# A change to a kernel

A Trainium2 kernel in raw Bass. Each change is traced through the code before it is run; then its result is given, and at the end why.

## The inputs

The reference program's inputs, by name, type and shape:

~~~text
x: float32 [8, 2048, 64]
adj: int32 [2048, 2048]
L0_gnn_W_w: float32 [64, 64]
L0_gnn_W_b: float32 [64]
L0_gnn_a: float32 [128, 2048]
L1_gnn_Wh: float32 [4, 64, 64]
L1_gnn_bh: float32 [4, 64]
L1_gnn_Wo: float32 [64, 256]
L1_gnn_bo: float32 [64]
L1_gnn_gamma: float32 [64]
L1_gnn_beta: float32 [64]
~~~

## The kernel

This version passes the check below. Parts that the changes do not touch are left out, as marked.

~~~python
from contextlib import ExitStack, contextmanager
import concourse.bass as bass
from concourse import mybir
ALU = mybir.AluOpType
ACT = mybir.ActivationFunctionType
AX = mybir.AxisListType
F32 = mybir.dt.float32
F16 = mybir.dt.float16
BF16 = mybir.dt.bfloat16
I32 = mybir.dt.int32
U32 = mybir.dt.uint32
P = 128
B, N, D = 8, 2048, 64
H = 4
NT = N // P
BD = B * D
BANK = 512
SCALE = 32768.0
MASKED_SCORE = 1e16
EPS = 1e-5
LAYER1 = B * H
INSTANCES = LAYER1 + B
OPERAND_DMAS = 6
# ... lines 24 to 29 stand in the diff
    with ctx:
        def sb(name, shape, dt):
            return ctx.enter_context(nc.sbuf_tensor(name, shape, dt))
        def dram(name, shape, dt):
            return nc.dram_tensor(name, shape, dt, kind="Internal").ap()
        made = {}
        def sem(name):
            if name not in made:
                made[name] = ctx.enter_context(nc.semaphore(name))
            return made[name]
        hT_d = dram("hT_d", [INSTANCES * P, N], F16)
        h_d = dram("h_d", [P, INSTANCES, NT * P], F16)
        z_d = dram("z_d", [P, LAYER1, NT * P], F16)
        mask = sb("mask", [P, NT * N], BF16)
        xs = sb("xs", [P, B * NT * D], F32)
        x_btc = xs[:, :].rearrange("p (b t c) -> p b t c", b=B, t=NT)
        ident = sb("ident", [P, P], F32)
# ... lines 47 to 51 left out
        bh_rows = sb("bh_rows", [P, H, D], F32)
# ... lines 53 to 56 left out
        operands = sb("operands", [P, 3, 2, N], F16)
        q_head = operands[:, 0]
        q_tail = operands[:, 1]
        k_both = operands[:, 2]
        v_parts = sb("v_parts", [P, 2, NT * P], F16)
        scores = sb("scores", [P, 2, N], F32)
        probs = sb("probs", [P, 2, N], F32)
        probsT = sb("probsT", [P, 2, 2, 4, BANK], F16)
        probsT_hi, probsT_lo = probsT[:, 0], probsT[:, 1]
        mask_slot = sb("mask_slot", [P, 2, N], BF16)
        outs = sb("outs", [P, 2, NT * D], F32)
        scratch = sb("scratch", [P, NT * D], F32)
        z_parts = scratch[:, :].bitcast(F16)
        neg_max0 = sb("neg_max0", [P, 2], F32)
        neg_max = sb("neg_max", [P, 2], F32)
        row_sum = sb("row_sum", [P, 2, NT], F32)
        row_inv = sb("row_inv", [P, 2, NT], F32)
# ... lines 74 to 77 left out
        a_in = v_parts[:, :, :].rearrange("p u n -> p (u n)").bitcast(F32)
        work = probsT[:, 0].rearrange("p a k n -> p (a k n)").bitcast(F32).rearrange("p (k n) -> p k n", k=4)
        work2 = outs[:, :, :].rearrange("p u n -> p (u n)").rearrange("p (k n) -> p k n", k=4)
        h32 = mask_slot[:, :, :].rearrange("p u n -> p (u n)").bitcast(F32)
        aT = probsT[:, 1].rearrange("p a k n -> p (a k n)").bitcast(F32).rearrange("p (t f) -> p t f", t=NT)
        a_work = (work, h32.rearrange("p (k n) -> p k n", k=4))
# ... lines 84 to 89 stand in the diff
            return ap.rearrange("p (b c) -> p b c", c=D)
        def attention(first, last, eng, step, peeled=2):
            def apart(instance, parity, tiles, fresh):
                for t in tiles:
                    def tile(lag, t=t):
# ... lines 95 to 108 stand in the diff
            with strided(eng, first, last - 2, 2) as i:
                for k in range(2):
                    body(i + k + 1, 1 - k)
# ... lines 112 to 118 stand in the diff
                yield i * by
        def col(ap, i, w=1):
            return ap[:, i * w:(i + 1) * w] if isinstance(i, int) else ap[:, bass.ts(i, w)]
        def gate(eng, name):
            eng.sem_inc(sem(f"{name}_gate"), 1)
        def since(eng, s, n):
            if not (isinstance(n, int) and n <= 0):
                eng.wait_ge(s, n)
# ... lines 127 to 136 left out
        def h_parts(u):
            return stage16(probs, u, 0, H * G * P)
# ... lines 139 to 142 left out
        def outs_free(eng, instance):
            since(eng, sem("outs_taken"), instance - 1)
        def units(eng, step):
            step(0, 0)
            step(1, 1)
            with strided(eng, 2, UNITS - 2, 2) as k:
                for u in range(2):
                    step(k + u, u)
            step(UNITS - 2, 0)
            step(UNITS - 1, 1)
        def within(k):
# ... lines 154 to 159 stand in the diff
            return parts.rearrange("p (h s k d) -> p s h k d", h=H, s=G, k=2)[:, :, :, part, :]
        def tile_part(u, part):
            return h_parts(u)[:, 0:G * P].rearrange("p (s k d) -> p s k d", s=G, k=2)[:, :, part, :]
        def stores(k, u):
            return (k - u) * 8
# ... lines 165 to 168 left out
        def finish(eng, c, u, half, name):
# ... lines 170 to 173 left out
            inverses = row_inv[:, u, half * (NT // 2):(half + 1) * (NT // 2)]
# ... lines 175 to 182 left out
            def then(instruction):
                steps.append(1)
                instruction.then_inc(sem(f"{name}_step"), 1)
                eng.wait_ge(sem(f"{name}_step"), len(steps) if last else c * FINISH_STEPS + len(steps))
# ... lines 187 to 223 left out
                eng.sem_inc(sem("outs_taken"), 1)
# ... lines 225 to 228 left out
        def _(sp):
# ... lines 230 to 236 left out
            sp.dma_start(bh_rows[:, :, :].rearrange("p h d -> p (h d)"),
                         bh.rearrange("h d -> (h d)").rearrange("(o n) -> o n", o=1).to_broadcast([P, H * D])).then_inc(sem("weights_loaded"), 16)
            sp.dma_start(a_in, a).then_inc(sem("weights_loaded"), 16)
            for k, row in enumerate((b0, bo, gamma, beta)):
                sp.dma_start(rows[:, k, :], row.rearrange("(o c) -> o c", o=1).to_broadcast([P, D])).then_inc(sem("weights_loaded"), 16)
            def load_adj(t, u):
                sp.dma_start(adj_slot[:, u, :],
                             adj.rearrange("(p t) m -> p (t m)", t=NT)[:, bass.ts(t, N)]).then_inc(sem(f"adj_loaded{u}"), 16)
# ... lines 245 to 253 left out
            for lo, hi in ((0, 112), (112, 127)):
                sp.dma_start(shifted[lo + 1:hi + 1, 0:BD], h_hi[lo:hi, (NT - 1) * BD:NT * BD]).then_inc(sem("shifted_in"), 16)
                sp.dma_start(shifted[lo + 1:hi + 1, BD:2 * BD], h_lo[lo:hi, (NT - 1) * BD:NT * BD]).then_inc(sem("shifted_in"), 16)
            with sp.Fori(0, B) as b:
# ... lines 258 to 266 stand in the diff
                                 hT_parts(u).rearrange("p (h n) -> p h n", h=H)).then_inc(sem(f"hT_stored{u}"), 16)
            for u in range(2):
                sp.wait_ge(sem(f"h_stored{u}"), 8 * UNITS)
                sp.wait_ge(sem(f"hT_stored{u}"), 8 * UNITS)
            def load_part(i, parity, k):
                s = sem(f"operands{parity}")
                if k == 5:
                    sp.dma_start(v_parts[:, parity, :], h_d[:, i, :] if isinstance(i, int) else h_d[:, bass.ds(i, 1), :]).then_inc(s, 16)
                    return
                to, half, part, rows_ = ((q_head, 0, 0, D), (q_tail, 0, 1, D), (k_both, 0, 0, P), (q_head, 1, 0, D), (q_tail, 1, 1, D))[k]
                at = i * P + part * D
                sp.dma_start(to[half * D:half * D + rows_, parity, :],
                             hT_d[at:at + rows_, :] if isinstance(i, int) else hT_d[bass.ds(at, rows_), :]).then_inc(s, 16)
            for i in range(2):
                for k in range(OPERAND_DMAS):
                    load_part(i, i, k)
            def step(g, u, instance, t, parity, tile):
# ... lines 284 to 303 stand in the diff
                             z_d[:, b * H:(b + 1) * H, j * G * P:(j + 1) * G * P] if isinstance(b, int) else
                             z_d[:, bass.ts(b, H), j * G * P:(j + 1) * G * P]).then_inc(sem(f"z_in{j % 2}"), 16)
            load_z(0, 0)
            load_z(0, 1)
            def serve_units(b, last):
                for j in range(NT // G):
# ... lines 310 to 315 left out
                    sp.dma_start(h_d[:, LAYER1 + b, j * G * P:(j + 1) * G * P] if isinstance(b, int) else
                                 h_d[:, bass.ds(b + LAYER1, 1), j * G * P:(j + 1) * G * P],
                                 h_parts(u)[:, 0:G * P]).then_inc(sem(f"h2_stored{u}"), 16)
# ... lines 319 to 324 left out
            serve_units(B - 1, True)
            for u in range(2):
                sp.wait_ge(sem(f"h2_stored{u}"), 8 * UNITS)
                sp.wait_ge(sem(f"h2T_stored{u}"), 8 * UNITS)
# ... lines 329 to 336 stand in the diff
        @block.gpsimd
        def _(pool):
            pool.memset(ident[:, :], 0.0).then_inc(sem("pool_const"), 1)
            pool.memset(node_on[:, :], 1.0).then_inc(sem("pool_const"), 1)
# ... lines 341 to 348 left out
            pool.tensor_copy(ident16[:, :], ident[:, :]).then_inc(sem("pool_const"), 1)
            pool.tensor_copy(ident_h[:, :], ident[:, :]).then_inc(sem("pool_const"), 1)
            pool.wait_ge(sem("x_loaded"), 16 * B)
# ... lines 352 to 356 left out
            with strided(pool, 0, NT, 2) as i:
                for v in range(2):
# ... lines 359 to 361 left out
                    pool.tensor_tensor(small[:, 3, w], small[:, 2, w], half_neg[:, 0:B], ALU.pow).then_inc(sem("a_rstd"), 1)
            pool.wait_ge(sem("x1_done"), NT)
            def part_step(k, u):
                since(pool, sem("p1_xT"), k - 1)
                gate(pool, "pool")
                x1 = col(xs, k, G * D).rearrange("p (s c) -> p s c", s=G)
                pool.tensor_copy(x_parts(u)[:, :, 0, :], x1).then_inc(sem("x1_hi"), 1)
# ... lines 369 to 411 stand in the diff
            pool.wait_ge(sem("z_stored"), 16 * LAYER1)
            with strided(pool, 0, B - 2, 2) as b:
                for u in range(2):
                    for half in range(2):
                        half_batch(b + u, u, half)
# ... lines 417 to 422 left out
            pool.wait_ge(sem("out_stored"), 16 * (2 * B - 1))
        @block.tensor
        def _(pe):
# ... lines 426 to 460 left out
            with strided(pe, 0, NT // 4, 2) as sweep:
                for u in range(2):
                    pe.wait_ge(sem("neigh_free"), 4 * (sweep + u) + 4)
                    pe.wait_ge(sem("mask_made"), 1)
                    def products(t, hi, lo, start, stop):
                        for j in range(4):
                            m = mask[:, bass.ds(t * N + (sweep + u) * (4 * P) + j * P, P)]
                            pe.matmul(ps[:, 4 * u + j, :], m, hi, start=start, stop=False)
                            last = pe.matmul(ps[:, 4 * u + j, :], m, lo, start=False, stop=stop)
                        return last
# ... lines 471 to 477 left out
            def turn_x1(k, u):
                since(pe, sem("x1_lo"), k + 1)
                since(pe, sem("p1_xT_copied"), k - 1)
# ... lines 481 to 484 left out
            def turn_h(k, u):
                pe.wait_ge(sem("p1_lo"), k + 1)
                since(pe, sem("p1_hT_a"), k)
                since(pe, sem("p1_hT_b"), k)
# ... lines 489 to 491 left out
            def p1_step(k, u):
                pe.wait_ge(sem("p1_xT_copied"), k + 1)
                since(pe, sem("p1_lo"), k - 1)
                for s in range(G):
                    o = ps[:, 2 + 2 * u + s // 2, (s % 2) * H * D:(s % 2 + 1) * H * D]
                    for part in range(2):
                        last = pe.matmul(o, xT_parts(u)[:, s * P:(s + 1) * P], w16[:, 0, part, :], start=(part == 0), stop=(part == 1))
                last.then_inc(sem("p1_h"), 1)
                if within(k + 1):
                    turn_x1(k + 1, 1 - u)
                if within(k - 1):
                    turn_h(k - 1, 1 - u)
            pe.wait_ge(sem("x1_done"), NT)
            turn_x1(0, 0)
            units(pe, p1_step)
# ... lines 507 to 529 stand in the diff
                        w, v, v_tail = slice(j * P, (j + 1) * P), slice(c * P, c * P + D), slice(c * P + D, (c + 1) * P)
                        hi, lo = probsT_hi[:, slot, q, w], probsT_lo[:, slot, q, w]
                        pe.matmul(ps[:, 7, 0:D], hi, v_parts[:, held, v], start=(c == 0), stop=False)
                        pe.matmul(ps[:, 7, 0:D], hi, v_parts[:, held, v_tail], start=False, stop=False)
                        last = pe.matmul(ps[:, 7, 0:D], lo, v_parts[:, held, v], start=False, stop=(c == NT - 1))
                    return last
                if t is not None:
                    if isinstance(t, int) and t == 0:
# ... lines 538 to 564 stand in the diff
                since(pe, sem("p2_zT_b"), k - 1)
                for c in range(H * G):
                    last = pe.transpose(banks16(2 * u, 2)[:, c * P:(c + 1) * P], z_in(u)[:, c * P:(c + 1) * P], ident_h[:, :])
                last.then_inc(sem("p2_zT"), 1)
            def turn_h2(k, u):
                pe.wait_ge(sem("p2_lo"), k + 1)
                since(pe, sem("p2_hT"), k - 1)
# ... lines 572 to 574 left out
            def p2_step(k, u):
                pe.wait_ge(sem("p2_zT_a"), k + 1)
                pe.wait_ge(sem("p2_zT_b"), k + 1)
                since(pe, sem("p2_lo"), k - 1)
# ... lines 579 to 594 left out
        def _(act):
# ... lines 596 to 598 left out
            with strided(act, 0, NT, 2) as t:
                for u in range(2):
# ... lines 601 to 604 left out
                    act.activation(h_hi[:, bass.ts(t + u, BD)], h32[:, u * BD:(u + 1) * BD], ACT.Copy,
                                   scale=node_on[:, bass.ds(t + u, 1)]).then_inc(sem("hi_made"), 1)
            act.wait_ge(sem("hsum_ready"), 1)
            act.copy(hsum[:, :], ps[:, 4, :]).then_inc(sem("hsum_copied"), 1)
# ... lines 609 to 612 left out
            def copy_xT(k, u):
                act.wait_ge(sem("p1_xT"), k + 1)
                since(act, sem("p1_h"), k - 1)
                act.copy(xT_parts(u), banks16(u, 1)[:, 0:G * P]).then_inc(sem("p1_xT_copied"), 1)
            def copy_hT(k, u):
                act.wait_ge(sem("p1_hT"), k + 1)
                since(act, sem(f"hT_stored{u}"), stores(k, u))
                act.copy(hT_parts(u)[:, 0:2 * G * P], banks16(6, 1)).then_inc(sem("p1_hT_a"), 1)
            def p1_step(k, u):
                act.wait_ge(sem("p1_h"), k + 1)
                since(act, sem("p1_hT"), k - 1)
                since(act, sem(f"h_stored{u}"), stores(k, u))
                act.copy(by_tiles(h_parts(u), 0), products(u)).then_inc(sem("p1_hi"), 1)
                if within(k + 1):
                    copy_xT(k + 1, 1 - u)
                if within(k - 1):
                    copy_hT(k - 1, 1 - u)
            copy_xT(0, 0)
            units(act, p1_step)
            copy_hT(UNITS - 1, 1)
            def step(g, u, instance, t, parity, tile):
                if isinstance(t, int) and t == 2:
# ... lines 635 to 659 stand in the diff
                act.copy(zT_parts(u)[:, 0:2 * G * P], banks16(2 * u, 1)).then_inc(sem("p2_zT_a"), 1)
            def p2_step(k, u):
                act.wait_ge(sem("p2_h"), k + 1)
                since(act, sem("p2_turned"), k - 1)
                since(act, sem(f"h2_stored{u}"), stores(k, u))
                act.copy(tile_part(u, 0), ps[:, 4 + u, 0:G * D].rearrange("p (s d) -> p s d", s=G)).then_inc(sem("p2_hi"), 1)
# ... lines 666 to 669 left out
            def copy_h2T(k, u):
                act.wait_ge(sem("p2_turned"), k + 1)
                since(act, sem(f"h2T_stored{u}"), stores(k, u))
# ... lines 673 to 678 left out
        def _(dve):
# ... lines 680 to 684 left out
            for k in range(2):
                dve.tensor_copy(w0T2[k * D:(k + 1) * D, k * D:(k + 1) * D], ps[0:D, 0, 0:D]).then_inc(sem("weights_copied"), 1)
# ... lines 687 to 716 left out
            with strided(dve, 0, NT, 8) as i0:
                for j in range(0, 8, 2):
# ... lines 719 to 742 left out
                    for v, i, w, sm in both:
                        dve.wait_ge(sem("a_y"), i + 1)
                        dve.tensor_reduce(sm[:, 0, :], pair(w[:, 1, :]), AX.X, ALU.add).then_inc(sem("a_mean"), 1)
                    for v, i, w, sm in both:
                        dve.wait_ge(sem("a_mean"), i + 1)
                        dve.scalar_tensor_tensor(pair(w[:, 2, :]), over(sm[:, 0, :]), -1.0 / D, pair(w[:, 1, :]),
                                                 ALU.mult, ALU.add).then_inc(sem("a_centred"), 1)
                    for v, i, w, sm in both:
                        dve.wait_ge(sem("a_squared"), i + 1)
                        dve.tensor_reduce(sm[:, 2, :], pair(w[:, 3, :]), AX.X, ALU.add).then_inc(sem("a_ssq"), 1)
                    for v, i, w, sm in both:
                        dve.wait_ge(sem("a_ssq"), i + 1)
                        dve.tensor_scalar(sm[:, 2, :], sm[:, 2, :], 1.0 / D, EPS, ALU.mult, ALU.add).then_inc(sem("a_var"), 1)
                    for v, i, w, sm in both:
                        dve.wait_ge(sem("a_rstd"), i + 1)
                        dve.wait_ge(sem("a_centred"), i + 1)
                        dve.tensor_tensor(x_btc[:, :, i, :], pair(w[:, 2, :]), over(sm[:, 3, :]), ALU.mult).then_inc(sem("x1_done"), 1)
            with dve.Fori(0, NT) as t:
# ... lines 761 to 763 left out
                m = mask[:, bass.ts(t, N)]
                dve.tensor_scalar(m, m, -1.0, MASKED_SCORE, ALU.add, ALU.mult).then_inc(sem("mask_ready"), 1)
            def copy_hT(k, u):
                dve.wait_ge(sem("p1_hT"), k + 1)
                since(dve, sem(f"hT_stored{u}"), stores(k, u))
# ... lines 769 to 774 stand in the diff
            units(dve, p1_step)
# ... lines 776 to 797 stand in the diff
                    remainder(3, u, g - 1)
                if t is not None:
                    masked(1)
                if tile(1):
                    for q in range(3):
                        remainder(q, 1 - u, g)
                if isinstance(t, int) and t == 1:
# ... lines 805 to 813 stand in the diff
                dve.tensor_copy(zT_parts(u)[:, 2 * G * P:4 * G * P], banks16(2 * u + 1, 1)).then_inc(sem("p2_zT_b"), 1)
            def p2_step(k, u):
                dve.wait_ge(sem("p2_hi"), k + 1)
                dve.tensor_tensor(tile_part(u, 1), ps[:, 4 + u, 0:G * D].rearrange("p (s d) -> p s d", s=G), tile_part(u, 0),
                                  ALU.subtract).then_inc(sem("p2_lo"), 1)
                if within(k + 1):
                    copy_zT(k + 1, 1 - u)
# ... lines 821 to 828 stand in the diff
        'L1_gnn_gamma', 'L1_gnn_beta']
def kernel(**inputs):
    import numpy as _np
    import concourse.bacc as _bacc
# ... lines 833 to 844 left out
~~~

## The check

Each version is built for the chip and then run in the instruction-level simulator with its race detector on. The run must end, and the outputs must be finite and agree with the reference within bounds. A version can fail by a data race, a semaphore race, a deadlock, NaN or inf, wrong values, a read of memory that it has not written, or a refusal by the build. The simulator fills memory that was never written with NaN and refuses most reads of bytes that still belong to an earlier tile.

## Change 1, to the kernel above

~~~diff
--- before.py
+++ after.py
@@ -24,6 +24,7 @@
 G = 4
 UNITS = B * NT // G
 FINISH_STEPS = 42
+FLUSH = 5
 HALF = NT // 2 * D
 def build(nc, x, adj, w0, b0, a, wh, bh, wo, bo, gamma, beta, out):
     ctx = ExitStack()
@@ -84,6 +85,11 @@
         w_nat = scratch[:, 0:7 * D]
         small = sb("small", [P, 4, NT], F32)
         stats = sb("stats", [P, 3, NT // 2], F32)
+        turned = probsT[:, :, :, :, :].rearrange("p a b k n -> p a (b k n)")
+        full = turned[:, :, 0:3 * 2 * BANK].bitcast(F32).rearrange("p u (k n) -> p u k n", k=3)
+        lead = turned[:, :, 0:3 * 2 * BANK].bitcast(BF16).rearrange("p u (k n w) -> p u k n w", k=3, w=2)[:, :, :, :, 1]
+        last_hi = turned[:, :, 3 * 2 * BANK:3 * 2 * BANK + BANK]
+        rest = mask_slot[:, :, :].bitcast(F16).rearrange("p u (k n) -> p u k n", k=4)
         ps = ctx.enter_context(nc.psum_tensor("ps", [P, 8, BANK], F32))
         block = ctx.enter_context(nc.Block())
         def pair(ap):
@@ -95,14 +101,14 @@
                         if t >= lag:
                             return parity, t - lag
                         return None if fresh else (1 - parity, NT + t - lag)
-                    step(instance * NT + t, t % 2, instance, t, parity, tile)
+                    step((instance - LAYER1) * NT + t, t % 2, instance, t, parity, tile)
             def head(instance, parity, fresh=False):
                 apart(instance, parity, range(2), fresh)
             def body(instance, parity, fresh=False):
                 apart(instance, parity, range(2, peeled), fresh)
                 with strided(eng, peeled, NT, 2) as t:
                     for u in range(2):
-                        step(instance * NT + t + u, u, instance, t + u, parity, lambda lag: (parity, t + u - lag))
+                        step((instance - LAYER1) * NT + t + u, u, instance, t + u, parity, lambda lag: (parity, t + u - lag))
             head(first, 0, True)
             body(first, 0, True)
             head(first + 1, 1)
@@ -112,7 +118,22 @@
                     head(i + k + 2, k)
             body(last - 1, 1)
             for t in range(NT, NT + 3):
-                step((last - 1) * NT + t, t % 2, last - 1, None, 1, lambda lag: (1, t - lag) if t - lag < NT else None)
+                step((last - 1 - LAYER1) * NT + t, t % 2, last - 1, None, 1, lambda lag: (1, t - lag) if t - lag < NT else None)
+        def unrolled(eng, step):
+            def run(i, p, fresh=False):
+                for t in range(NT):
+                    def back(lag, t=t):
+                        if t >= lag:
+                            return i, p, t - lag
+                        return None if fresh else (i - 1, 1 - p, NT + t - lag)
+                    step(i * NT + t, i, t, p, back)
+            run(0, 0, True)
+            with eng.Fori(0, LAYER1 // 2 - 1) as r:
+                run(r * 2 + 1, 1)
+                run(r * 2 + 2, 0)
+            run(LAYER1 - 1, 1)
+            for t in range(NT, NT + FLUSH):
+                step((LAYER1 - 1) * NT + t, LAYER1, t, 0, lambda lag: (LAYER1 - 1, 1, t - lag) if t - lag < NT else None)
         @contextmanager
         def strided(eng, first, end, by):
             with eng.Fori(first // by, end // by) as i:
@@ -154,6 +175,15 @@
             return not isinstance(k, int) or 0 <= k < UNITS
         ones16 = k_both[:, 1, 0:P]
         TURN_BANK = (4, 5, 6, 5)
+        BANK_OF = ((4, 5, 6, 4), (6, 5, 4, 6))
+        MIDDLE = (5, 4)
+        PLACE = ((0, 1, 2), (0, 2, 1))
+        def out_slot(tt):
+            return ps[:, 7, tt % 8 * D:(tt % 8 + 1) * D]
+        def value_sum(u):
+            return scores[:, u, N // 2:N]
+        def value_parts(u):
+            return outs[:, u, :].bitcast(F16)
         def products(u):
             return ps[:, 2 + 2 * u:4 + 2 * u, :].rearrange("p a n -> p (a n)").rearrange("p (s h d) -> p s h d", s=G, h=H)
         def by_tiles(parts, part):
@@ -258,9 +288,9 @@
                 for j in range(NT // G):
                     u = j % 2
                     k = b * (NT // G) + j
-                    sp.wait_ge(sem("p1_lo"), k + 1)
+                    sp.wait_ge(sem("p1_value_lo"), k + 1)
                     sp.dma_start(h_d[:, bass.ts(b, H), j * G * P:(j + 1) * G * P],
-                                 h_parts(u).rearrange("p (h n) -> p h n", h=H)).then_inc(sem(f"h_stored{u}"), 16)
+                                 value_parts(u).rearrange("p (h n) -> p h n", h=H)).then_inc(sem(f"h_stored{u}"), 16)
                     sp.wait_ge(sem("p1_hT_a"), k + 1)
                     sp.wait_ge(sem("p1_hT_b"), k + 1)
                     sp.dma_start(hT_d[bass.ts(b, H * P), j * G * P:(j + 1) * G * P].rearrange("(h q) n -> q h n", h=H),
@@ -284,20 +314,31 @@
                 if t is None:
                     return
                 if not (isinstance(g, int) and g == 0):
-                    sp.wait_ge(sem("masked1"), g)
+                    sp.wait_ge(sem("l2_masked1"), g)
                     gate(sp, "sp")
                 sp.dma_start(mask_slot[:, 1 - u, :], col(mask, (t + 1) % NT, N)).then_inc(sem(f"mask_staged{1 - u}"), 16)
                 k = t - 2 if isinstance(t, int) else OPERAND_DMAS
                 if 0 <= k < OPERAND_DMAS and more(instance):
                     if k == 0:
-                        sp.wait_ge(sem("weighed"), instance * NT)
+                        sp.wait_ge(sem("l2_weighed"), instance * NT)
                         gate(sp, "sp")
                     load_part(instance + 1, 1 - parity, k)
             def more(instance):
                 return not isinstance(instance, int) or instance not in (0, LAYER1 - 1, LAYER1, INSTANCES - 1)
-            sp.wait_ge(sem("mask_ready"), NT)
-            sp.dma_start(mask_slot[:, 0, :], mask[:, 0:N]).then_inc(sem("mask_staged0"), 16)
-            attention(0, LAYER1, sp, step, 2 + OPERAND_DMAS)
+            def store_z(i):
+                sp.wait_ge(sem("outs_taken"), i + 1)
+                gate(sp, "sp")
+                sp.dma_start(z_d[:, i, :] if isinstance(i, int) else z_d[:, bass.ds(i, 1), :], z_parts).then_inc(sem("z_stored"), 16)
+            def layer1_step(g, i, t, p, back):
+                if t == 3 and not isinstance(i, int):
+                    sp.wait_ge(sem("weighed"), i * NT)
+                    gate(sp, "sp")
+                    for k in range(OPERAND_DMAS):
+                        load_part(i + 1, 1 - p, k)
+                if t == 5 and not (isinstance(i, int) and i == 0):
+                    store_z(i - 1)
+            unrolled(sp, layer1_step)
+            store_z(LAYER1 - 1)
             sp.wait_ge(sem("z_stored"), 16 * LAYER1)
             def load_z(b, j):
                 sp.dma_start(z_in(j % 2).rearrange("p (h n) -> p h n", h=H),
@@ -329,8 +370,9 @@
             for i in range(2):
                 for k in range(OPERAND_DMAS):
                     load_part(LAYER1 + i, i, k)
+            sp.dma_start(mask_slot[:, 0, :], mask[:, 0:N]).then_inc(sem("mask_staged0"), 16)
             attention(LAYER1, INSTANCES, sp, step, 2 + OPERAND_DMAS)
-            sp.wait_ge(sem("mask_staged0"), 16 * (INSTANCES * NT // 2 + 1))
+            sp.wait_ge(sem("mask_staged0"), 16 * (B * NT // 2 + 1))
             sp.wait_ge(sem("last_done"), 1)
             sp.dma_start(half_out(B - 1, 1), half_x1(2 * B - 1)).then_inc(sem("last_stored"), 16)
             sp.wait_ge(sem("last_stored"), 16)
@@ -369,43 +411,62 @@
                 pool.wait_ge(sem("x1_hi"), k + 1)
                 gate(pool, "pool")
                 pool.tensor_tensor(x_parts(u)[:, :, 1, :], x1, x_parts(u)[:, :, 0, :], ALU.subtract).then_inc(sem("x1_lo"), 1)
-            units(pool, part_step)
-            with pool.Fori(0, B) as b:
-                for h in range(H):
-                    i = b * H + h
-                    z = outs[:, h % 2, :]
-                    zv = z.rearrange("p (t d) -> p t d", t=NT)
-                    parts = z_parts.rearrange("p (t k d) -> p t k d", t=NT, k=2)
-                    pool.wait_ge(sem("out_copied"), (i + 1) * NT)
+            def value_step(k, u):
+                pool.wait_ge(sem("p1_value"), k + 1)
+                gate(pool, "pool")
+                since(pool, sem(f"h_stored{u}"), stores(k, u))
+                gate(pool, "pool")
+                v = value_sum(u).rearrange("p (s h d) -> p s h d", s=G, h=H)
+                pool.tensor_copy(by_tiles(value_parts(u), 0), v).then_inc(sem("p1_value_hi"), 1)
+                pool.wait_ge(sem("p1_value_hi"), k + 1)
+                gate(pool, "pool")
+                pool.tensor_tensor(by_tiles(value_parts(u), 1), v, by_tiles(value_parts(u), 0), ALU.subtract).then_inc(sem("p1_value_lo"), 1)
+            def p1_step(k, u):
+                part_step(k, u)
+                if within(k - 2):
+                    value_step(k - 2, u)
+            units(pool, p1_step)
+            value_step(UNITS - 2, 0)
+            value_step(UNITS - 1, 1)
+            def remainder(q, place, u, g, source):
+                pool.wait_ge(sem(source), g - 1)
+                gate(pool, "pool")
+                if q == 0:
+                    since(pool, sem("weighed"), g - 3)
                     gate(pool, "pool")
-                    pool.wait_ge(sem("inverse"), (i + 1) * NT)
+                pool.tensor_tensor(rest[:, u, q, :], full[:, u, place, :], lead[:, u, place, :], ALU.subtract).then_inc(sem(f"part_lo{q}"), 1)
+            def split_z(i, p, k):
+                n = i * 4 + k + 1
+                z = outs[:, p, k * 4 * D:(k + 1) * 4 * D].rearrange("p (t d) -> p t d", t=4)
+                parts = z_parts.rearrange("p (t k d) -> p t k d", t=NT, k=2)[:, k * 4:(k + 1) * 4]
+                inverses = row_inv[:, p, k * 4:(k + 1) * 4].rearrange("p (t o) -> p t o", o=1).to_broadcast([P, 4, D])
+                pool.wait_ge(sem("z_leaky"), n)
+                gate(pool, "pool")
+                pool.wait_ge(sem("inverse"), n)
+                gate(pool, "pool")
+                pool.tensor_tensor(z, z, inverses, ALU.mult).then_inc(sem("z_scaled"), 1)
+                pool.wait_ge(sem("z_scaled"), n)
+                gate(pool, "pool")
+                if k == 0:
+                    since(pool, sem("z_stored"), i * 16)
                     gate(pool, "pool")
-                    pool.tensor_tensor(zv, zv, row_inv[:, h % 2, :].rearrange("p (t o) -> p t o", o=1).to_broadcast([P, NT, D]),
-                                       ALU.mult).then_inc(sem("z_scaled"), 1)
-                    pool.wait_ge(sem("z_scaled"), i + 1)
-                    gate(pool, "pool")
-                    pool.tensor_tensor(zv, zv, bh_rows[:, h:h + 1, :].to_broadcast([P, NT, D]), ALU.add).then_inc(sem("z_biased"), 1)
-                    pool.wait_ge(sem("z_biased"), i + 1)
-                    gate(pool, "pool")
-                    pool.wait_ge(sem("z_stored"), i * 16)
-                    gate(pool, "pool")
-                    pool.tensor_scalar(scratch[:, :], z, 0.0, -0.8, ALU.min, ALU.mult).then_inc(sem("z_less"), 1)
-                    pool.wait_ge(sem("z_less"), i + 1)
-                    gate(pool, "pool")
-                    pool.tensor_tensor(z, z, scratch[:, :], ALU.add).then_inc(sem("z_leaky"), 1)
-                    pool.wait_ge(sem("z_leaky"), i + 1)
-                    gate(pool, "pool")
-                    pool.tensor_copy(parts[:, :, 0, :], zv).then_inc(sem("z_hi"), 1)
-                    pool.wait_ge(sem("z_hi"), i + 1)
-                    gate(pool, "pool")
-                    pool.tensor_tensor(parts[:, :, 1, :], zv, parts[:, :, 0, :], ALU.subtract).then_inc(sem("outs_taken"), 1)
-                    pool.wait_ge(sem("outs_taken"), i + 1)
-                    gate(pool, "pool")
-                    pool.dma_start(z_d[:, bass.ds(i, 1), :], z_parts).then_inc(sem("z_stored"), 16)
+                pool.tensor_copy(parts[:, :, 0, :], z).then_inc(sem("z_hi"), 1)
+                pool.wait_ge(sem("z_hi"), n)
+                gate(pool, "pool")
+                pool.tensor_tensor(parts[:, :, 1, :], z, parts[:, :, 0, :], ALU.subtract).then_inc(sem("outs_taken" if k == 3 else "z_lo"), 1)
+            def layer1_step(g, i, t, p, back):
+                u = t % 2
+                if back(2):
+                    remainder(0, 0, u, g, "first_copied")
+                    remainder(1, PLACE[u][1], u, g, "mid_copied")
+                    remainder(2, PLACE[u][2], u, g, "mid_copied")
+                if back(5) and back(5)[2] % 4 == 3:
+                    split_z(back(5)[0], back(5)[1], back(5)[2] // 4)
+            unrolled(pool, layer1_step)
             def half_batch(b, u, half):
                 c = 2 * b + half
-                pool.wait_ge(sem("out_copied"), (b + LAYER1) * NT + (half + 1) * (NT // 2))
-                pool.wait_ge(sem("inverse"), (b + LAYER1) * NT + (half + 1) * (NT // 2))
+                pool.wait_ge(sem("l2_out_copied"), b * NT + (half + 1) * (NT // 2))
+                pool.wait_ge(sem("l2_inverse"), b * NT + (half + 1) * (NT // 2))
                 gate(pool, "pool")
                 finish(pool, c, u, half, "f")
                 pool.dma_start(half_out(b, half), half_x1(c)).then_inc(sem("out_stored"), 16)
@@ -507,23 +568,23 @@
             turn_h(UNITS - 1, 1)
             def step(g, u, instance, t, parity, tile):
                 def half(c):
-                    since(pe, sem(f"masked{c}"), g)
+                    since(pe, sem(f"l2_masked{c}"), g)
                     for q in range(2):
                         o = ps[:, 2 * c + q, :]
                         w = slice((2 * c + q) * BANK, (2 * c + q + 1) * BANK)
                         k = col(k_both[:, parity], t, P)
                         pe.matmul(o, k, q_head[:, parity, w], start=True, stop=False)
                         last = pe.matmul(o, k, q_tail[:, parity, w], start=False, stop=True)
-                    last.then_inc(sem(f"scores{c}"), 1)
+                    last.then_inc(sem(f"l2_scores{c}"), 1)
                 new, old = tile(1), tile(2)
                 def turn(q, slot):
                     for j in range(4):
                         c = 4 * q + j
                         last = pe.matmul(ps[:, TURN_BANK[q], j * P:(j + 1) * P], probs[:, slot, c * P:(c + 1) * P], ident[:, :],
                                          start=(j == 0), stop=(j == 3), is_transpose=True, skip_group_check=True)
-                    last.then_inc(sem(f"turned{q}"), 1)
+                    last.then_inc(sem(f"l2_turned{q}"), 1)
                 def weigh(q, lag):
-                    pe.wait_ge(sem(f"part_lo{q}"), g - lag + 1)
+                    pe.wait_ge(sem(f"l2_part_lo{q}"), g - lag + 1)
                     slot, held = (u - lag) % 2, tile(lag)[0]
                     for j in range(4):
                         c = 4 * q + j
@@ -538,27 +599,73 @@
                         pe.wait_ge(sem(f"operands{parity}"), (instance - parity) * (8 * OPERAND_DMAS) + 16 * OPERAND_DMAS)
                     half(0)
                 if old:
-                    pe.wait_ge(sem("part_lo1"), g - 1)
+                    pe.wait_ge(sem("l2_part_lo1"), g - 1)
                     turn(3, u)
                 if t is not None:
                     half(1)
                 if new:
-                    pe.wait_ge(sem("exp_done"), g)
-                    since(pe, sem("part_lo0"), g - 1)
+                    pe.wait_ge(sem("l2_exp_done"), g)
+                    since(pe, sem("l2_part_lo0"), g - 1)
                     turn(0, 1 - u)
                 if tile(3):
                     weigh(2, 3)
-                    weigh(3, 3).then_inc(sem("weighed"), 1)
+                    weigh(3, 3).then_inc(sem("l2_weighed"), 1)
                 if new:
-                    since(pe, sem("part_lo3"), g - 1)
+                    since(pe, sem("l2_part_lo3"), g - 1)
                     turn(1, 1 - u)
-                    since(pe, sem("part_lo2"), g - 1)
+                    since(pe, sem("l2_part_lo2"), g - 1)
                     turn(2, 1 - u)
                 if old:
-                    since(pe, sem("out_copied"), g - 2)
+                    since(pe, sem("l2_out_copied"), g - 2)
                     weigh(0, 2)
                     weigh(1, 2)
-            attention(0, LAYER1, pe, step, 4)
+            def layer1_step(g, i, t, p, back):
+                u = t % 2
+                live = t < NT
+                turning = back(2)
+                if live and t == 0:
+                    pe.wait_ge(sem(f"operands{p}"), (i - p) * (8 * OPERAND_DMAS) + 16 * OPERAND_DMAS)
+                for b in range(4):
+                    c = b // 2
+                    if live and b % 2 == 0:
+                        since(pe, sem(f"masked{c}"), g)
+                    if turning and b == 0:
+                        pe.wait_ge(sem("exp_done"), g - 1)
+                        since(pe, sem("mid_copied"), g - 2)
+                    if turning and b == 2:
+                        since(pe, sem("part_lo3"), g - 2)
+                    if turning and b == 3:
+                        pe.wait_ge(sem("first_copied"), g - 1)
+                    for j in range(4):
+                        if live:
+                            at = b * BANK + j // 2 * (BANK // 2)
+                            w = slice(at, at + BANK // 2)
+                            o = ps[:, b, j // 2 * (BANK // 2):(j // 2 + 1) * (BANK // 2)]
+                            rows_ = (q_head, q_tail)[j % 2]
+                            scored = pe.matmul(o, k_both[:, p, t * P:(t + 1) * P], rows_[:, p, w], start=(j % 2 == 0), stop=(j % 2 == 1))
+                            if j == 3 and b % 2 == 1:
+                                scored.then_inc(sem(f"scores{c}"), 1)
+                        if turning:
+                            key = (4 * b + j) * P
+                            flipped = pe.matmul(ps[:, BANK_OF[u][b], j * P:(j + 1) * P], probs[:, u, key:key + P], ident[:, :],
+                                                start=(j == 0), stop=(j == 3), is_transpose=True, skip_group_check=True)
+                            if j == 3:
+                                flipped.then_inc(sem(f"turned{b}"), 1)
+                if back(3):
+                    old, held, tt = back(3)
+                    if tt % 4 == 0:
+                        since(pe, sem("out_copied"), old * 4 + tt // 4 - 1)
+                    for q in range(4):
+                        pe.wait_ge(sem(f"part_lo{q}"), g - 2)
+                        for j in range(4):
+                            w, c = slice(j * P, (j + 1) * P), 4 * q + j
+                            v, v_tail = slice(c * P, c * P + D), slice(c * P + D, (c + 1) * P)
+                            hi = last_hi[:, 1 - u, w] if q == 3 else lead[:, 1 - u, PLACE[1 - u][q], w]
+                            pe.matmul(out_slot(tt), hi, v_parts[:, held, v], start=(c == 0), stop=False)
+                            pe.matmul(out_slot(tt), hi, v_parts[:, held, v_tail], start=False, stop=False)
+                            added = pe.matmul(out_slot(tt), rest[:, 1 - u, q, w], v_parts[:, held, v], start=False, stop=(c == NT - 1))
+                    added.then_inc(sem("weighed"), 1)
+            unrolled(pe, layer1_step)
             def turn_z(k, u):
                 pe.wait_ge(sem(f"z_in{u}"), (k - u) * 8 + 16)
                 since(pe, sem("p2_zT_a"), k - 1)
@@ -635,25 +742,47 @@
                     outs_free(act, instance)
                 if tile(1):
                     old, tt = tile(1)
-                    act.wait_ge(sem("masked1"), g)
-                    since(act, sem("turned3"), g - 2)
+                    act.wait_ge(sem("l2_masked1"), g)
+                    since(act, sem("l2_turned3"), g - 2)
                     act.activation(probs[:, 1 - u, :], scores[:, 1 - u, :], ACT.Exp, bias=neg_max[:, 1 - u:2 - u], scale=-1.0,
-                                   accum_out=col(row_sum[:, old], tt)).then_inc(sem("exp_done"), 1)
+                                   accum_out=col(row_sum[:, old], tt)).then_inc(sem("l2_exp_done"), 1)
                 def head(q, slot, n):
-                    act.wait_ge(sem(f"turned{q}"), n)
-                    act.activation(probsT_hi[:, slot, q, :], ps[:, TURN_BANK[q], :], ACT.Copy, scale=SCALE).then_inc(sem(f"part_hi{q}"), 1)
+                    act.wait_ge(sem(f"l2_turned{q}"), n)
+                    act.activation(probsT_hi[:, slot, q, :], ps[:, TURN_BANK[q], :], ACT.Copy, scale=SCALE).then_inc(sem(f"l2_part_hi{q}"), 1)
                 if tile(2):
                     head(3, u, g - 1)
                 if tile(1):
                     head(0, 1 - u, g)
                 if tile(3):
                     old, tt = tile(3)
-                    act.wait_ge(sem("weighed"), g - 2)
-                    act.activation(col(outs[:, old], tt, D), ps[:, 7, 0:D], ACT.Copy, scale=1.0 / SCALE).then_inc(sem("out_copied"), 1)
+                    act.wait_ge(sem("l2_weighed"), g - 2)
+                    act.activation(col(outs[:, old], tt, D), ps[:, 7, 0:D], ACT.Copy, scale=1.0 / SCALE).then_inc(sem("l2_out_copied"), 1)
                 if tile(1):
                     head(1, 1 - u, g)
                     head(2, 1 - u, g)
-            attention(0, LAYER1, act, step, 4)
+            def layer1_step(g, i, t, p, back):
+                u = t % 2
+                if back(1):
+                    old, held, tt = back(1)
+                    act.wait_ge(sem("masked1"), g)
+                    since(act, sem("turned3"), g - 2)
+                    act.activation(probs[:, 1 - u, :], scores[:, 1 - u, :], ACT.Exp, bias=neg_max[:, 1 - u:2 - u], scale=-1.0,
+                                   accum_out=row_sum[:, held, tt:tt + 1]).then_inc(sem("exp_done"), 1)
+                if back(4) and back(4)[2] % 4 == 3:
+                    old, held, tt = back(4)
+                    k = tt // 4
+                    act.wait_ge(sem("weighed"), g - 3)
+                    if k == 0:
+                        outs_free(act, old)
+                    act.activation(outs[:, held, k * 4 * D:(k + 1) * 4 * D], ps[:, 7, k % 2 * 4 * D:(k % 2 + 1) * 4 * D], ACT.Copy,
+                                   scale=1.0 / SCALE).then_inc(sem("out_copied"), 1)
+                if back(2):
+                    since(act, sem("weighed"), g - 3)
+                    act.wait_ge(sem("turned2"), g - 1)
+                    act.activation(full[:, u, 1:3, :], ps[:, MIDDLE[u]:MIDDLE[u] + 2, :], ACT.Copy, scale=SCALE).then_inc(sem("mid_copied"), 1)
+                    act.wait_ge(sem("turned3"), g - 1)
+                    act.activation(last_hi[:, u, :], ps[:, BANK_OF[u][3], :], ACT.Copy, scale=SCALE).then_inc(sem("part_hi3"), 1)
+            unrolled(act, layer1_step)
             def copy_zT(k, u):
                 act.wait_ge(sem("p2_zT"), k + 1)
                 since(act, sem("p2_h"), k - 1)
@@ -769,6 +898,10 @@
                 dve.tensor_copy(hT_parts(u)[:, 2 * G * P:4 * G * P], banks16(7, 1)).then_inc(sem("p1_hT_b"), 1)
             def p1_step(k, u):
                 dve.wait_ge(sem("p1_hi"), k + 1)
+                since(dve, sem("p1_value_lo"), k - 1)
+                dve.tensor_tensor(value_sum(u).rearrange("p (s h d) -> p s h d", s=G, h=H), products(u),
+                                  bh_rows[:, :, :].rearrange("p (o h) d -> p o h d", o=1).to_broadcast([P, G, H, D]),
+                                  ALU.add).then_inc(sem("p1_value"), 1)
                 dve.tensor_tensor(by_tiles(h_parts(u), 1), products(u), by_tiles(h_parts(u), 0), ALU.subtract).then_inc(sem("p1_lo"), 1)
                 if within(k - 1):
                     copy_hT(k - 1, 1 - u)
@@ -776,22 +909,22 @@
             copy_hT(UNITS - 1, 1)
             def step(g, u, instance, t, parity, tile):
                 def masked(c):
-                    dve.wait_ge(sem(f"scores{c}"), g + 1)
+                    dve.wait_ge(sem(f"l2_scores{c}"), g + 1)
                     if c == 1:
-                        dve.wait_ge(sem("masked0"), g + 1)
+                        dve.wait_ge(sem("l2_masked0"), g + 1)
                     w = slice(c * 2 * BANK, (c + 1) * 2 * BANK)
                     if c == 0:
                         dve.wait_ge(sem(f"mask_staged{u}"), (g - u) * 8 + 16)
-                        since(dve, sem("exp_done"), g - 1)
+                        since(dve, sem("l2_exp_done"), g - 1)
                     gate(dve, "dve")
                     start = 3.0e38 if c == 0 else neg_max0[:, u:u + 1]
                     dve.tensor_tensor_reduce(scores[:, u, w], ps[:, 2 * c:2 * c + 2, :].rearrange("p a n -> p (a n)"), mask_slot[:, u, w],
                                              -1.0, start, ALU.add, ALU.min,
-                                             (neg_max0 if c == 0 else neg_max)[:, u:u + 1]).then_inc(sem(f"masked{c}"), 1)
+                                             (neg_max0 if c == 0 else neg_max)[:, u:u + 1]).then_inc(sem(f"l2_masked{c}"), 1)
                 def remainder(q, slot, n):
-                    dve.wait_ge(sem(f"part_hi{q}"), n)
+                    dve.wait_ge(sem(f"l2_part_hi{q}"), n)
                     dve.scalar_tensor_tensor(probsT_lo[:, slot, q, :], ps[:, TURN_BANK[q], :], SCALE, probsT_hi[:, slot, q, :],
-                                             ALU.mult, ALU.subtract).then_inc(sem(f"part_lo{q}"), 1)
+                                             ALU.mult, ALU.subtract).then_inc(sem(f"l2_part_lo{q}"), 1)
                 if t is not None:
                     masked(0)
                 if tile(2):
@@ -805,9 +938,45 @@
                     outs_free(dve, instance)
                 if tile(1):
                     new, tt = tile(1)
-                    dve.wait_ge(sem("exp_done"), g)
-                    dve.reciprocal(col(row_inv[:, new], tt), col(row_sum[:, new], tt)).then_inc(sem("inverse"), 1)
-            attention(0, LAYER1, dve, step)
+                    dve.wait_ge(sem("l2_exp_done"), g)
+                    dve.reciprocal(col(row_inv[:, new], tt), col(row_sum[:, new], tt)).then_inc(sem("l2_inverse"), 1)
+            def layer1_step(g, i, t, p, back):
+                u = t % 2
+                if back(2):
+                    dve.wait_ge(sem("turned0"), g - 1)
+                    since(dve, sem("weighed"), g - 3)
+                    dve.tensor_scalar(full[:, u, 0, :], ps[:, BANK_OF[u][0], :], SCALE, None, ALU.mult).then_inc(sem("first_copied"), 1)
+                for c in range(2):
+                    if t < NT:
+                        dve.wait_ge(sem(f"scores{c}"), g + 1)
+                        if c == 0:
+                            since(dve, sem("exp_done"), g - 1)
+                        else:
+                            dve.wait_ge(sem("masked0"), g + 1)
+                        gate(dve, "dve")
+                        w = slice(c * 2 * BANK, (c + 1) * 2 * BANK)
+                        start = 3.0e38 if c == 0 else neg_max0[:, u:u + 1]
+                        dve.tensor_tensor_reduce(scores[:, u, w], ps[:, 2 * c:2 * c + 2, :].rearrange("p a n -> p (a n)"),
+                                                 mask[:, t * N + c * 2 * BANK:t * N + (c + 1) * 2 * BANK], -1.0, start, ALU.add, ALU.min,
+                                                 (neg_max0 if c == 0 else neg_max)[:, u:u + 1]).then_inc(sem(f"masked{c}"), 1)
+                if back(5) and back(5)[2] % 4 == 3:
+                    old, held, tt = back(5)
+                    k = tt // 4
+                    dve.wait_ge(sem("out_copied"), old * 4 + k + 1)
+                    four = outs[:, held, k * 4 * D:(k + 1) * 4 * D]
+                    dve.scalar_tensor_tensor(four, four, 0.2, four, ALU.mult, ALU.max).then_inc(sem("z_leaky"), 1)
+                if back(2):
+                    dve.wait_ge(sem("part_hi3"), g - 1)
+                    dve.scalar_tensor_tensor(rest[:, u, 3, :], ps[:, BANK_OF[u][3], :], SCALE, last_hi[:, u, :],
+                                             ALU.mult, ALU.subtract).then_inc(sem("part_lo3"), 1)
+                    old, held, tt = back(2)
+                    if tt % 4 == 3:
+                        if tt == 3:
+                            outs_free(dve, old)
+                        dve.wait_ge(sem("exp_done"), g - 1)
+                        dve.reciprocal(row_inv[:, held, tt - 3:tt + 1], row_sum[:, held, tt - 3:tt + 1]).then_inc(sem("inverse"), 1)
+            dve.wait_ge(sem("mask_ready"), NT)
+            unrolled(dve, layer1_step)
             def copy_zT(k, u):
                 dve.wait_ge(sem("p2_zT"), k + 1)
                 since(dve, sem("p2_h"), k - 1)
@@ -821,8 +990,8 @@
             copy_zT(0, 0)
             units(dve, p2_step)
             attention(LAYER1, INSTANCES, dve, step)
-            dve.wait_ge(sem("out_copied"), INSTANCES * NT)
-            dve.wait_ge(sem("inverse"), INSTANCES * NT)
+            dve.wait_ge(sem("l2_out_copied"), B * NT)
+            dve.wait_ge(sem("l2_inverse"), B * NT)
             dve.wait_ge(sem("f_done"), 2 * B - 1)
             finish(dve, 2 * B - 1, 1, 1, "last")
 _INS = ['x', 'adj', 'L0_gnn_W_w', 'L0_gnn_W_b', 'L0_gnn_a', 'L1_gnn_Wh', 'L1_gnn_bh', 'L1_gnn_Wo', 'L1_gnn_bo',
~~~

### Trace

1. The hunks in order.
- `FLUSH = 5` is a new constant.
- New views: `full`, `lead` and `last_hi` over `probsT`, and `rest` over `mask_slot`.
- `attention` now counts g from `(instance - LAYER1) * NT`. `unrolled` is new, for layer 1.
- New constants and helpers: `BANK_OF`, `MIDDLE`, `PLACE`, `out_slot` (bank 7, eight slots), `value_sum` (upper half of `scores`), `value_parts` (`outs` as F16).
- SP: `h_d` is stored from `value_parts` after `p1_value_lo`; layer 2 semaphores are renamed `l2_*`; `store_z` and `layer1_step` are new; the first layer 2 mask load moves.
- Pool: `value_step`, `remainder`, `split_z` replace the old z block.
- PE, ACT, DVE: layer 1 steps of their own; DVE adds `p1_value`.

2. Sizes of the views. `probsT` holds 2*2*4*512 = 8192 F16 per partition; `turned` is [P, 2, 4096]. `full` takes 3072 F16 per slot, which is 1536 F32, so [P,2,3,512]. `lead` takes the odd BF16 halves, the high half of each little-endian F32, so bf16 by truncation. `last_hi` is 3072..3584. `rest` is `mask_slot` [P,2,2048] as F16, [P,2,4,512]. All fit. `n w` splits 1024 into 512 by 2. The bitcasts are on a strided three-dimensional view whose last dim is contiguous.

3. Matmul dtypes. `lead` (BF16) as stationary with `v_parts` (F16) as moving. Is a mix legal? The old code did not mix F32 with another dtype, in a transpose or elsewhere. In the mask product, `m` is BF16 and `hi` is `h_hi`, whose dtype is in left-out lines. Both are 16-bit, and the Trainium skill does not say that two non-fp32 types may not mix. The step-2 stride in `lead` is a column step of 2, in range of the weight load.

4. Precision. `full` is 32768*p; `lead` keeps 8 bits; the rest is up to 2^-7 * 32768 = 256, in F16 with 11 bits, giving a relative total of about 2^-18. The old scheme gave about 2^-22. The second product, lead by v_tail, is kept and rest by v_tail is dropped: 2^-7 * 2^-11 = 2^-18. That is small enough for normal bounds.

5. Algebra of z. Values gain the bias: `v = h + bh`, so sum(p*v)/sum(p) = z + bh. The leaky slope 0.2 is applied before the positive scaling by the inverse; max(0.2x, x) is positively homogeneous. The old form x + min(x,0)*(-0.8) is the same function. `bh_rows` is [P,H,D]; the view `p (o h) d -> p o h d` broadcast to [P,G,H,D] matches `products(u)` "p (s h d)". Are layer 2 values affected? Those go to `h_d` from `h_parts` under `serve_units`, unchanged. The scores use `hT`, still from unbiased `h_parts`. Consistent.

6. `p1_value` hazards. DVE waits `p1_hi` k+1, which follows `p1_h`, then waits `p1_value_lo` k-1, so Pool has finished unit k-2 before the buffer is rewritten. Is there a cycle? Pool `value_step(k-2)` runs after `part_step(k)`; `part_step(k)` waits `p1_xT` k-1, that is unit k-2 turned. DVE at k needs value(k-2), which needs `part_step(k)`. PE turns x1(k+1) after products k; `part_step(k)` needs only units up to k-2. No loop. PE's p1_step waits `p1_lo` k-1, emitted after `p1_value`, so the bank is also free of the value read.

7. Do `scores` upper halves overlap other layer 1 staging? `x_parts`, `xT_parts`, `hT_parts` are in left-out lines; `h_parts` uses `stage16(probs, ...)`, H*G*P = 2048 F16... with both parts, `H*G*P` = 2048 columns of F16, 1024 F32. `value_sum` takes 1024 F32 above 1024 in `scores`. `value_parts(u)` is `outs[:, u, :]`, 1024 F32 = 2048 F16, matching 4*4*128 = 2048. Whether `hT_parts` (2048 F16 = 1024 F32) shares `scores` with x staging cannot be read here. `outs` aliases `work2`, used by the adjacency/x1 stage, finished by `x1_done` NT, which Pool waits on.

8. `h_stored` waits. ACT still waits `since h_stored{u} stores(k,u)` before writing `h_parts`, but the store no longer reads `h_parts`. What now orders the `h_parts` rewrite? Its readers are PE's `turn_h` and DVE's subtract. ACT at k waits `p1_hT` k-1, so unit k-2 is turned, after `p1_lo`. Closed. Pool waits `h_stored{u}` (k-u)*8 before rewriting `value_parts`: k=2 needs 16, one store. Total at the end is 8*UNITS = 16*UNITS/2, unchanged. Deadlock check: ACT at k=2 waits h_stored0 >= 16, which needs value_lo of unit 0, done by Pool in its step 2 after part_step(2). That needs `p1_xT` >= 1 and perhaps `x1_lo`; PE's turn_x1(1) is in p1_step(0). No circle. SP order: in unit k it waits value_lo k+1, then the hT parts k+1, stores. For unit k=1: value_step(1) follows part_step(3), which waits p1_xT >= 2, unit 1 turned in PE step 0. ACT at k=3 waits h_stored1 >= 16. SP first stores hT of unit 0, needing p1_hT_a of unit 0, ACT's step 1; earlier. Fine.

9. Layer 1 SP loads. The first loads for i=0,1 are printed. At t == 3 with symbolic i, `weighed >= i*NT`, then part loads for i+1 into 1-p. i runs 1..30, so loads for 2..31. PE at g = i*NT+2 emits weighed i*NT (lag 3: the tile of t=15 of i-1 at g = i*NT+2). Covers v_parts of i-1; k_both and q of i-1 were read before. Operand count for instance i: (i-p)*48+96: i=2 gives 192 = two loads of 96. Good. Can later increments meet an earlier wait? Loads of i+2 on the same parity wait on `weighed` (i+1)*NT, later than PE's wait. Good.

10. Masks. `mask_slot` is used as `rest` from layer 1 g=2. Earlier uses of `mask_slot`, through `h32`, precede phase 1. DVE reads `mask` directly and waits `mask_ready` NT on its own semaphore. Then SP writes `mask_slot[:,0]` after layer 2's h2 stores, which follow the last z store and therefore all of layer 1 weighing. `mask_slot[:,1]` comes later still. The final count: 16*(B*NT/2+1); slot 0 loads are one plus one each odd t, 64 of them. Agrees. `neg` value: mask tile is BF16 both ways.

11. PE/DVE/ACT banks in layer 1. `BANK_OF[0]=(4,5,6,4)`, `[1]=(6,5,4,6)`. ACT copies banks 5,6 for u=0 as places 1,2: q1 bank 5, q2 bank 6, PLACE[0]=(0,1,2). For u=1 banks 4,5: place 1 is bank 4 = q2, place 2 is bank 5 = q1; PLACE[1]=(0,2,1) gives q1→2, q2→1. Correct. u is the parity at g, and the turned tile is g-2, same parity.

12. Bank reuse. At g (u=0) PE writes q0 into bank 4; previous use was q2 by u=1 at g-1, read by ACT's mid copy of that step: `mid_copied` g-2 is met once the g-1 copy is done (step g increments to g-1). Good. q1 into 5: same wait. q2 into 6: previous was q3 of g-1, read by ACT `part_hi3` and DVE `part_lo3`; wait `part_lo3` g-2. DVE's `part_lo3` follows part_hi3. q3 into 4 after q0: wait `first_copied` g-1. Good. First layer 1 step, g=2: earlier phase banks 4..7 were read by phase 1 copies. Q0 into bank 4, q1 into 5: phase 1 products(1) bank 4-5, read by DVE `p1_lo`, PE waited on in `turn_h`. Bank 6: `p1_hT_a` copy of the last unit. ACT's exp follows it in order, and `exp_done` g-1 at g=2 is waited. Bank 7 is written at g=3 after `part_lo3` from DVE, which follows the DVE `copy_hT`. Score banks 0..3 at g=0: banks 0,1 held xT (ACT copies, `p1_xT_copied`), 2,3 products of u=0, before `p1_lo` of unit UNITS-2. PE waited those.

13. Bank 7 output: two concurrent users. PE writes slots tt%8 while ACT reads slots of the previous four. ACT's copy at g (lag 4, tt%4==3) waits `weighed >= g-3`. PE at step g+... weigh for tile tt+1 at tt%4==0 waits `out_copied >= old*4 + tt//4 - 1`. For old=0, tt=4: the wait is 0, so `since` passes at once. So PE writes bank 7 slot 4 (tile 4, at g=7) without waiting for ACT's copy of tiles 0..3, which ACT issues at g=7 (lag 4, tt=3), as weighed >= 4. PE emits weighed 4 at g=6 and starts tile 4 in bank 7 at g=7 once `part_lo*` are >= 5.

14. Does anything else order the two? ACT at g=7 issues exp, then the output copy, then mid_copied of g=7. PE's weighing at g=7 waits part_lo{q} >= 5. Counts: the step at g increments to g-1, so 5 is made by step g=6. Before that PE issues scores and turns at g=7: these wait exp_done >= 6 (ACT step 6 made it: exp_done at g is g), mid_copied 5, part_lo3 5, first_copied >= 6, the last from DVE step 7, which waits turned0 6 and weighed 4. None waits on ACT's step 7 copy. ACT in step 7 waits masked1 >= 7 (made in DVE step 6) and turned3 >= 5, exp of tile 6, then copies 256 columns. So the copy reads bank 7 columns 0..255 while PE may write columns 256..319.

15. Are these the same bytes? No: the slots differ, 0..3 against 4..7. The Trainium skill's PSUM page says a bank × quadrant hit by TensorE and ScalarE at once is `PSUM_COLLISION` even at disjoint columns. Timing: PE's step 7 needs 16 score matmuls plus 16 fp32 transposes before weighing; ACT's step 7 exp (2048 columns, about 2 µs) starts after masked1 of tile 6. PE's first gate for step 7's scores is masked0 >= 7, also tile 6, before masked1. The ACT exp of tile 6 then overlaps PE's turns; the copy follows it. PE weighing begins after roughly 16*~0.1 plus transposes, so the overlap is plausible and nothing prevents it.

16. A second matter is `start=(c == 0)` clearing bank-wide bits: each slot's group finishes before the next opens, so values hold. Slot reuse: tile 8 waits out_copied >= 1, covering slots 0..3. Only the same-bank conflict stays open.

17. Remaining places. Pool `remainder` q0 waits `weighed` g-3, gating `rest` reuse; q1 and q2 follow in order with the pool steps; DVE's `rest` q3 follows its own `weighed` wait. `full` slot: ACT waits weighed g-3 (tile g-4 of the same slot). Pool's read of `full` precedes that weighing through part_lo. `split_z` at lag 5: n = i*4+k+1; z_leaky from DVE the same step, inverse in step lag 2. `store_z(i-1)` at t=5: outs_taken >= i; split of k=3 for i-1 is at g = i*NT+4. `outs_free(act, old)` needs outs_taken >= old-1, fine. row_sum reuse at parity: tile 0 of i+2 is far later than the reciprocal, ordered through DVE masked waits. `z_stored` i*16 before k=0 of `z_parts`: store_z(i-1) precedes. No circle: FLUSH 5 reaches lag 5 for tile 15 at t=20, the last flush index. Complete.

18. Weighing. Arithmetic, counts and buffer ownership hold in the printed lines. The fault that stands is bank 7 shared by PE's tile tt%4==0 writes and ACT's copy of the preceding four, with the wait one group too weak for a bank-level rule. Whether the detector treats disjoint columns as a conflict decides it; a PSUM bank conflict is the forecast.

Verdict before the run: it fails with a data race (chance of passing: 50 in 100).

### Result

The version failed with a data race.

~~~text
PsumBankConflict: PSUM bank conflict (core 0): PE WRITE(ps) and the earlier Activation READ(ps) both use PSUM bank 7, partitions 0-31, and nothing orders them: the earlier instruction is Activation instruction #167 and engine PE is only synchronized with Activation instructions through #165.
Prior Instruction I-12550 : ACT Activation wait:S[weighed]>=4 out=[dt.float32@outs_set:[[2048, 128], [1, 256]]] in=[dt.float32@ps_set+3584:[[4096, 128], [1, 256]], 0, 0.000030517578125, 0] func=ActivationFunctionType.Copy  update:S[out_copied]++1
Current Instruction I-4372 :  PE Matmult wait:S[part_lo0]>=5 out=[dt.float32@ps_set+3840:[[4096, 128], [1, 64]]] in=[dt.float16@v_parts_set:[[4096, 128], [1, 64]], dt.bfloat16@probsT_set+1:[[8192, 128], [2, 128]]] start_tensor_calc=True stop_tensor_calc=False tile_size=(128, 128) tile_position=(0, 0) 
~~~

## Trying a fix

Steps 13 to 15 found this fault: Activation #167 reads bank 7 under `weighed` >= 4, while the PE matmul under `part_lo0` >= 5 knows Activation only through #165. PE needs the preceding group's copy. Another miscounting stands in SP's layer 2 loads, `l2_weighed` against absolute `instance * NT`, unreachable beyond 128.

~~~diff
--- before.py
+++ after.py
@@ -321,5 +321,5 @@
                 if 0 <= k < OPERAND_DMAS and more(instance):
                     if k == 0:
-                        sp.wait_ge(sem("l2_weighed"), instance * NT)
+                        sp.wait_ge(sem("l2_weighed"), (instance - LAYER1) * NT)
                         gate(sp, "sp")
                     load_part(instance + 1, 1 - parity, k)
@@ -655,5 +655,5 @@
                     old, held, tt = back(3)
                     if tt % 4 == 0:
-                        since(pe, sem("out_copied"), old * 4 + tt // 4 - 1)
+                        since(pe, sem("out_copied"), old * 4 + tt // 4)
                     for q in range(4):
                         pe.wait_ge(sem(f"part_lo{q}"), g - 2)
~~~

At g=7 PE now waits for `out_copied` >= 1. ACT's copy needs only `weighed` 4, `masked1` 7 and `turned3` 5, all reachable before PE's weighing, so no circle forms. The next copy waits for later weighing. SP's count at instance 33 becomes 16, which PE reaches at its t == 2 step. The remaining risk is a fault further on: layer 2 handover through left-out lines, or the bounds under the coarser split. Chance of passing: 80 in 100.

The patched version passed the check.

The run confirms that the version with both hunks passes; neither was tested alone, the simulator never reached the second fault, and the patched version was not run on a chip. The second hunk cures the bank 7 conflict by a real order, and the first repairs the layer 2 count. What is given up is the overlap of ACT's four-slot copy with PE's weighing of the next group's first tile. The rest of the change stays.

## Why change 1 failed

The deciding rule is that two engines may not use one PSUM bank × quadrant at once. It comes from the message and the PSUM page of the Trainium skill, which includes disjoint columns. The base kernel used one slot and waited `since(pe, sem("out_copied"), g - 2)` before every tile.

The second rule is that a wait on a semaphore must ask for no more than its own increments supply. Before the change one `weighed` counted both layers, so `instance * NT` fitted layer 2 too.

By that page a chip is harmed whenever the accesses overlap: `PSUM_COLLISION`, and mostly wrong data for the reader. How often they would overlap is not run.

The trace in hindsight. The forecast was right. Step 13 decided it, with the wait of 0 at g = 7; steps 14 and 15 added the missing order and the rule for disjoint columns. The doubt in step 18, whether the detector objects to disjoint columns, is settled: it does.

Step 18 is false in "Arithmetic, counts and buffer ownership hold". `sp.wait_ge(sem("l2_weighed"), instance * NT)` at instance 33 asks for 528, while layer 2 raises `l2_weighed` only to B*NT = 128. By the count that would be a hang after layer 1; no run reached it and no step looked at it. The patched version mends both places and passed.

Step 7 rested on left-out lines, and step 15's timings were a guess.

To carry over. When a change packs several output slots into one PSUM bank and copies them in groups, check that the first write of the next group is ordered after the previous group's copy, by its own wait or through another, and judge the conflict by bank × quadrant and not by column. When a semaphore is split per layer, recount every wait on the new name from zero.
